# Row normalisation moved from the vector to the scalar engine, the low half of h3 moved to GpSimd, and the epilogue steps of the fourth pass re-timed

A Trainium2 kernel in raw Bass, reviewed for correctness before it was run.

## The reference

~~~python
import numpy as np
import jax
import jax.numpy as jnp
def _softmax(x, axis=-1):
    return jax.nn.softmax(x, axis=axis)
def _gelu(x):
    return jax.nn.gelu(x, approximate=True)
def _silu(x):
    return jax.nn.silu(x)
def _sigmoid(x):
    return jax.nn.sigmoid(x)
def _layernorm(x, axis=-1, eps=1e-05):
    m = jnp.mean(x, axis=axis, keepdims=True)
    v = jnp.var(x, axis=axis, keepdims=True)
    return (x - m) / jnp.sqrt(v + eps)
def _scatter_add(tgt, idx, src, axis=0):
    return tgt.at[idx].add(src)
def _segment_sum(src, seg, n):
    return jax.ops.segment_sum(src, seg, n)
kernel_name = 'mk_adj_resnorm_d2_adj_r2_e395fe'
def setup_inputs(seed: int=0):
    np.random.seed(seed)
    _w = jnp.asarray
    def _rec_inputs():
        import jax
        import jax.numpy as jnp
        _gk = jax.random.key(seed)
        x = -0.000929 + 1 * jax.random.normal(jax.random.fold_in(_gk, 1), (4096, 128), jnp.float32)
        _w = (1.0 + jnp.arange(4096, dtype=jnp.float32)) ** (-0.5)
        _w = _w / _w.mean()
        _pij = jnp.clip(0.000488281 * _w[:, None] * _w[None, :], 0.0, 1.0)
        _a = jax.random.uniform(jax.random.fold_in(_gk, 2), (4096, 4096)) < _pij
        _a = jnp.logical_or(_a, jnp.swapaxes(_a, -1, -2))
        _a = jnp.logical_or(_a, jnp.eye(4096, dtype=bool))
        _af = _a.astype(jnp.float32)
        _af = _af * jax.random.uniform(jax.random.fold_in(_gk, 3), (4096, 4096), jnp.float32, 0.05, 0.0598829)
        adj = _af
        return (x, adj)
    x, adj = _rec_inputs()
    def _L0_gnn_setup():
        import jax, jax.numpy as jnp
        import numpy as np
        N, F_DIM, H_DIM = (4096, 128, 128)
        def _gwnn_layer(features, wavelets, wavelets_inv, W, filt):
            xw = features @ W
            spec = wavelets_inv @ xw
            spec = filt[:, None] * spec
            return wavelets @ spec
        key = jax.random.key(seed)
        ks = jax.random.split(key, 7)
        inp = {'input': jax.random.normal(ks[0], (N, F_DIM), dtype=jnp.float32), 'wavelets': jax.random.normal(ks[1], (N, N), dtype=jnp.float32) / np.sqrt(N), 'wavelets_inv': jax.random.normal(ks[2], (N, N), dtype=jnp.float32) / np.sqrt(N), 'W1': jax.random.uniform(ks[3], (F_DIM, H_DIM), dtype=jnp.float32, minval=-np.sqrt(6.0 / (F_DIM + H_DIM)), maxval=np.sqrt(6.0 / (F_DIM + H_DIM))), 'f1': jax.random.uniform(ks[4], (N,), dtype=jnp.float32, minval=0.9, maxval=1.1), 'W2': jax.random.uniform(ks[5], (H_DIM, H_DIM), dtype=jnp.float32, minval=-np.sqrt(6.0 / (H_DIM + H_DIM)), maxval=np.sqrt(6.0 / (H_DIM + H_DIM))), 'f2': jax.random.uniform(ks[6], (N,), dtype=jnp.float32, minval=0.9, maxval=1.1)}
        return inp
    _L0_gnn_all = _L0_gnn_setup()
    _L0_gnn_in = {k: v for k, v in _L0_gnn_all.items() if k in ('W1', 'f1', 'W2', 'f2')}
    del _L0_gnn_all
    def _L1_gnn_setup():
        import jax, jax.numpy as jnp
        import numpy as np
        N, D_IN, D_OUT = (4096, 128, 128)
        key = jax.random.key(seed)
        k1, k2, k3, k4, k5, k6 = jax.random.split(key, 6)
        bound = 1.0 / np.sqrt(D_IN)
        return {'h1': jax.random.normal(k1, (N, D_IN), dtype=jnp.float32), 'adj': jax.random.uniform(k2, (N, N), dtype=jnp.float32), 'negadj': jax.random.uniform(k3, (N, N), dtype=jnp.float32), 'W1': jax.random.uniform(k4, (D_OUT, D_IN), jnp.float32, -bound, bound), 'W2': jax.random.uniform(k5, (D_OUT, D_IN), jnp.float32, -bound, bound), 'Wf': jax.random.uniform(k6, (D_OUT, D_IN), jnp.float32, -bound, bound)}
    _L1_gnn_all = _L1_gnn_setup()
    _L1_gnn_in = {k: v for k, v in _L1_gnn_all.items() if k in ('W1', 'W2', 'Wf')}
    del _L1_gnn_all
    return {'x': x, 'adj': adj, 'L0_gnn_W1': _L0_gnn_in['W1'], 'L0_gnn_f1': _L0_gnn_in['f1'], 'L0_gnn_W2': _L0_gnn_in['W2'], 'L0_gnn_f2': _L0_gnn_in['f2'], 'L1_gnn_W1': _L1_gnn_in['W1'], 'L1_gnn_W2': _L1_gnn_in['W2'], 'L1_gnn_Wf': _L1_gnn_in['Wf']}
def reference(x, adj, L0_gnn_W1, L0_gnn_f1, L0_gnn_W2, L0_gnn_f2, L1_gnn_W1, L1_gnn_W2, L1_gnn_Wf):
    import jax
    import jax.numpy as jnp
    def _L0_gnn_ref(input, wavelets, wavelets_inv, W1, f1, W2, f2):
        import jax, jax.numpy as jnp
        import numpy as np
        N, F_DIM, H_DIM = (4096, 128, 128)
        def _gwnn_layer(features, wavelets, wavelets_inv, W, filt):
            xw = features @ W
            spec = wavelets_inv @ xw
            spec = filt[:, None] * spec
            return wavelets @ spec
        h1 = jax.nn.relu(_gwnn_layer(input, wavelets, wavelets_inv, W1, f1))
        out = _gwnn_layer(h1, wavelets, wavelets_inv, W2, f2)
        return out
    def _L1_gnn_ref(h1, adj, negadj, W1, W2, Wf):
        import jax, jax.numpy as jnp
        import numpy as np
        N, D_IN, D_OUT = (4096, 128, 128)
        h3 = h1 @ W1.T
        h4 = h1 @ W2.T
        hf = h1 @ Wf.T
        s = jax.nn.sigmoid(-(h3 @ h4.T))
        posx = s * adj
        negx = (1.0 - s) * negadj
        return hf + posx @ hf - negx @ hf
    x = _layernorm(x + _L0_gnn_ref(x, adj, adj, L0_gnn_W1, L0_gnn_f1, L0_gnn_W2, L0_gnn_f2), axis=-1)
    x = _layernorm(x + _L1_gnn_ref(x, adj, adj, L1_gnn_W1, L1_gnn_W2, L1_gnn_Wf), axis=-1)
    return x
_drawn_inputs = setup_inputs
def setup_inputs(seed=0):
    import zlib
    import numpy as np
    out = dict(_drawn_inputs(seed))
    spreads = {}
    factors = {'L0_gnn_W1': 8.0, 'L0_gnn_f1': 8.0, 'L0_gnn_W2': 8.0, 'L0_gnn_f2': 8.0}
    for name, (base, spread) in spreads.items():
        noise = np.random.default_rng([zlib.crc32(name.encode()), seed]).standard_normal(out[name].shape)
        drawn = base * np.exp(spread * noise) if base else spread * noise
        out[name] = jnp.asarray(drawn.astype(out[name].dtype))
    for name, factor in factors.items():
        out[name] = (out[name] * factor).astype(out[name].dtype)
    return out
~~~

## The kernel before

This version passed the check below.

~~~python
import numpy as np
import concourse.bass as bass
import concourse.mybir as mybir
F32 = mybir.dt.float32
F32R = mybir.dt.float32r
ALU = mybir.AluOpType
ACT = mybir.ActivationFunctionType
P = 128
N = 4096
D = 128
IB = 512
NI = N // IB
RC = IB // P
TC = 2
TW = TC * IB
NT = N // (TC * P)
KEPT = 2
NS = NT - KEPT
LEAD = 3
RING = 7
SPLITS = 4
TANHS = 4
POOL_PASS = 3
POOL_TILES = (5, 11)
LAST = 4
EPS = 1e-5
def build(nc, adj, x_rows, x_cols, weights, filters, identity, out):
    base = nc.sbuf_base
    place = [(base + 31) // 32 * 32]
    def sb(name, free, dtype, at=None):
        if at is None:
            at = place[0]
            place[0] += -(-free * 4 // 32) * 32
        return nc.alloc_sbuf_tensor_at(name, [P, free], dtype, offset=at), at
    v = [[None, None], [None, None]]
    v[0][0], _ = sb("v_even_high", N, F32R)
    v[0][1], _ = sb("v_even_low", N, F32R)
    v[1][0], odd_at = sb("v_odd_high", N, F32R)
    v[1][1], odd_low_at = sb("v_odd_low", N, F32R)
    x_t, _ = sb("x_t", N, F32, odd_at)
    tanh_tiles, _ = sb("tanh_tiles", TANHS * TW, F32, odd_at)
    late_tiles, _ = sb("late_tiles", KEPT * TW, F32, odd_low_at)
    kept, kept_at = sb("kept", NI * KEPT * TW, F32)
    kept_r, _ = sb("kept_r", NI * KEPT * TW, F32R, kept_at)
    KB = KEPT * TW
    H4_HIGH, H4_LOW, H3, RESIDUAL = 0, IB, 2 * IB, 3 * IB
    ring, _ = sb("ring", RING * TW, F32)
    high, _ = sb("high", SPLITS * TW, F32R)
    low, _ = sb("low", SPLITS * TW, F32R)
    h3_high, _ = sb("h3_high", 2 * IB, F32R)
    h3_low, _ = sb("h3_low", 2 * IB, F32R)
    out_t, _ = sb("out_t", IB, F32)
    rows, _ = sb("rows", IB, F32)
    x1_t, _ = sb("x1_t", IB, F32)
    w, _ = sb("w", 5 * D, F32)
    filt, _ = sb("filt", 2 * NI * RC, F32)
    ident, _ = sb("ident", P, F32)
    stats, _ = sb("stats", RC * 6, F32)
    moments, _ = sb("moments", RC * 2, F32)
    variance, _ = sb("variance", RC, F32)
    rstd, _ = sb("rstd", RC, F32)
    power, _ = sb("power", RC, F32)
    assert place[0] <= nc.sbuf_usable_end, (place[0], nc.sbuf_usable_end)
    acc = nc.alloc_psum_tensor("acc", [P, 2 * IB], F32)
    score = nc.alloc_psum_tensor("score", [P, 2 * TW], F32)
    small = nc.alloc_psum_tensor("small", [P, IB], F32)
    small2 = nc.alloc_psum_tensor("small2", [P, IB], F32)
    sem = {}
    for name in (
        "weights_loaded", "late_loaded", "x_loaded", "stored",
        "tile_used", "rows_ready", "x1t_ready", "h34_ready", "score_ready",
        "high_ready", "out_t_ready", "v_high_ready", "x1t_copied", "h3_copied", "h4_high_ready",
        "h3_high_ready", "tanh_ready",
        "low_ready", "rows_taken", "v_low_ready", "stats_ready", "stats_seen", "moments_ready", "variance_ready",
        "norm_ready", "h4_low_ready", "h3_low_ready", "signed_ready",
        "power_ready", "pool_low_ready", "rstd_ready", "partial_ready", "residual_ready",
    ):
        sem[name] = nc.alloc_semaphore(name)
    ring_loaded = [nc.alloc_semaphore(f"ring_loaded{s}") for s in range(RING)]
    xt_loaded = [nc.alloc_semaphore(f"xt_loaded{g}") for g in range(NI)]
    def tile_in(t, block):
        if t < NS:
            return ring[:, (t % RING) * TW:(t % RING + 1) * TW]
        return kept[:, bass.ds(block * KB + (t - NS) * TW, TW)]
    def tile_in_last(t):
        if t < NS:
            return ring[:, (t % RING) * TW:(t % RING + 1) * TW]
        return late_tiles[:, (t - NS) * TW:(t - NS + 1) * TW]
    def split_slot(buffer, t):
        return buffer[:, (t % SPLITS) * TW:(t % SPLITS + 1) * TW]
    def tanh_slot(t):
        return tanh_tiles[:, (t % TANHS) * TW:(t % TANHS + 1) * TW]
    def bank(block):
        return acc[:, bass.ds((block % 2) * IB, IB)]
    def group(buffer, g):
        return buffer[:, bass.ds(g * IB, IB)]
    def kept_part(buffer, block, part):
        return buffer[:, bass.ds(block * KB + part, IB)]
    def chunk(c):
        return slice(c * D, (c + 1) * D)
    def weight(k):
        return w[:, k * D:(k + 1) * D]
    W1, W2, W3, W4, WF = range(5)
    def wait_tile_loaded(eng, b, t):
        eng.wait_ge(ring_loaded[t % RING], (b * 2 + (t // RING + 1)) * 16)
    def pool_tiles(q):
        return POOL_TILES if q == POOL_PASS else ()
    def wait_low(eng, q, I, t):
        if t < 0:
            I, t = I - 1, t + NT
            if isinstance(I, int) and I < 0:
                q, I = q - 1, NI - 1
        helped = pool_tiles(q)
        if t in helped:
            eng.wait_ge(sem["pool_low_ready"], I * len(helped) + (helped.index(t) + 1))
        else:
            before = NI * (NT * q - (len(POOL_TILES) if q > POOL_PASS else 0))
            eng.wait_ge(sem["low_ready"],
                        I * (NT - len(helped)) + (before + t + 1 - sum(k <= t for k in helped)))
    AHEAD = dict(evacuate=3, transpose=1, take=5, split=6, split_low=7, stats=6, moments=7, norm=9,
                 transpose2=6, x1t=9, project=8, project_out=11, project2=10, h4_low=12, hf=13,
                 hf_low=14)
    CLOSE = dict(evacuate=1, transpose=2, take=3, stats=4, moments=5, norm=6,
                 transpose2=6, x1t=7, project=7, project_out=8, project2=8, h4_low=9, hf=10,
                 hf_low=10)
    H3_SPLIT = 10
    block = nc.Block()
    block.__enter__()
    @block.sync
    def _(sp):
        def load_tile(row, t):
            nc.sync.dma_start(ring[:, (t % RING) * TW:(t % RING + 1) * TW],
                              adj[bass.ds((row * NT + t) * P, P), :]).then_inc(ring_loaded[t % RING], 16)
        def wait_slot(q, I, t):
            wait_low(sp, q, I, t - RING if t >= RING else t - RING - KEPT)
        def load_pair(buffer, offset, row):
            dst = buffer[:, bass.ds(offset, KB)].rearrange("p (t n) -> p t n", t=KEPT)
            src = adj[bass.ds((row * NT + NS) * P, KEPT * P), :].rearrange("(t p) n -> p t n", p=P)
            nc.sync.dma_start(dst, src).then_inc(sem["late_loaded"], 16)
        def load_x(I):
            nc.sync.dma_start(kept_part(kept, I, RESIDUAL),
                              x_rows[bass.ds(I * P, P), :]).then_inc(sem["x_loaded"], 16)
        def store_rows(J):
            sp.wait_ge(sem["norm_ready"], NI + J + 1)
            nc.sync.dma_start(out[bass.ds(J * P, P), :], rows[:, :]).then_inc(sem["stored"], 16)
        sp.sem_inc(sem["stored"], 16)
        nc.sync.dma_start(w[:, :], weights[:, :]).then_inc(sem["weights_loaded"], 16)
        nc.sync.dma_start(filt[:, :], filters[:, :]).then_inc(sem["weights_loaded"], 16)
        nc.sync.dma_start(ident[:, :], identity[:, :]).then_inc(sem["weights_loaded"], 16)
        def load_x_t(g):
            nc.sync.dma_start(x_t[:, g * IB:(g + 1) * IB],
                              x_cols[:, g * IB:(g + 1) * IB]).then_inc(xt_loaded[g], 16)
        load_x_t(0)
        for t in range(NS):
            if t >= RING:
                wait_low(sp, 0, 0, t - RING)
            load_tile(0, t)
            if t + 1 < NI:
                load_x_t(t + 1)
            if t == RING:
                load_pair(kept, 0, 0)
        with sp.Fori(1, NI) as I:
            for t in range(NS):
                wait_slot(0, I, t)
                load_tile(I, t)
                if t == RING:
                    sp.wait_ge(sem["late_loaded"], I * 16)
                    load_pair(kept, I * KB, I)
        for q in (1, 2):
            for t in range(NS):
                wait_slot(q, 0, t)
                load_tile(0, t)
            with sp.Fori(1, NI) as I:
                for t in range(NS):
                    wait_slot(q, I, t)
                    load_tile(I, t)
        for t in range(NS):
            wait_slot(3, 0, t)
            load_tile(0, t)
        with sp.Fori(1, NI) as I:
            for t in range(NS):
                wait_slot(3, I, t)
                load_tile(I, t)
                if t == RING:
                    wait_low(sp, 3, I, -1)
                    load_x(I - 1)
        for t in range(NS):
            if t >= RING:
                sp.wait_ge(sem["signed_ready"], t - RING + 1)
            else:
                wait_slot(LAST, 0, t)
            load_tile(0, t)
            if t == RING:
                wait_low(sp, LAST, 0, -1)
                load_x(NI - 1)
            if t == RING + 1:
                sp.wait_ge(sem["tile_used"], LAST * NI * NT)
                load_pair(late_tiles, 0, 0)
        with sp.Fori(1, NI) as I:
            for t in range(NS):
                sp.wait_ge(sem["signed_ready"],
                           I * NT + (t - RING + 1 if t >= RING else t - RING + 1 - KEPT))
                load_tile(I, t)
                if t == RING + 1:
                    sp.wait_ge(sem["signed_ready"], I * NT)
                    load_pair(late_tiles, 0, I)
                if t == NS - 2:
                    store_rows(I - 1)
        store_rows(NI - 1)
        sp.wait_ge(sem["stored"], (NI + 1) * 16)
    @block.tensor
    def _(pe):
        def project_x(g):
            pe.wait_ge(xt_loaded[g], 16)
            if g:
                pe.wait_ge(sem["v_low_ready"], g)
            for c in range(RC):
                last = nc.tensor.matmul(small[:, chunk(c)], lhsT=x_t[:, g * IB + c * P:g * IB + (c + 1) * P],
                                        rhs=weight(W1), start=True, stop=True)
            last.then_inc(sem["rows_ready"], 1)
        def product(q, I, t):
            wait_low(pe, q, I, t)
            for c in range(TC):
                J = t * TC + c
                v_high, v_low = (v[q % 2][half][:, J * D:(J + 1) * D] for half in (0, 1))
                a_high, a_low = (split_slot(buf, t)[:, c * IB:(c + 1) * IB] for buf in (high, low))
                nc.tensor.matmul(bank(I), lhsT=v_high, rhs=a_high, start=J == 0, stop=False)
                nc.tensor.matmul(bank(I), lhsT=v_high, rhs=a_low, start=False, stop=False)
                last = nc.tensor.matmul(bank(I), lhsT=v_low, rhs=a_high, start=False,
                                        stop=J == NT * TC - 1)
            last.then_inc(sem["tile_used"], 1)
        def transposed_rows(q, J):
            pe.wait_ge(sem["out_t_ready"], J + (q * NI + 1))
            if q < LAST:
                pe.wait_ge(sem["rows_taken"], J + NI * (q + 1))
            if q == 3:
                if not (isinstance(J, int) and J == 0):
                    pe.wait_ge(sem["v_low_ready"], J + NI * LAST)
            if q == LAST:
                pe.wait_ge(sem["rows_taken"], J + NI * (q + 1))
                pe.wait_ge(sem["v_low_ready"], NI * (LAST + 1))
            for c in range(RC):
                if q == 1:
                    last = nc.tensor.matmul(small[:, chunk(c)], lhsT=out_t[:, c * P:(c + 1) * P],
                                            rhs=weight(W2), start=True, stop=True)
                else:
                    last = nc.tensor.transpose(small[:, chunk(c)], out_t[:, c * P:(c + 1) * P], ident[:, :])
            last.then_inc(sem["rows_ready"], 1)
        def transposed_x1(J):
            pe.wait_ge(sem["norm_ready"], J + 1)
            for c in range(RC):
                last = nc.tensor.transpose(small2[:, c * P:(c + 1) * P], rows[:, chunk(c)], ident[:, :])
            last.then_inc(sem["x1t_ready"], 1)
        def scores_operands(J):
            pe.wait_ge(sem["x1t_copied"], J + 1)
            nc.tensor.matmul(small[:, :], lhsT=weight(W3), rhs=x1_t[:, :], start=True, stop=True)
            nc.tensor.matmul(small2[:, :], lhsT=weight(W4), rhs=x1_t[:, :],
                             start=True, stop=True).then_inc(sem["h34_ready"], 1)
        def value_rows(J):
            pe.wait_ge(sem["h3_copied"], J + 1)
            for c in range(RC):
                last = nc.tensor.matmul(small[:, chunk(c)], lhsT=x1_t[:, c * P:(c + 1) * P],
                                        rhs=weight(WF), start=True, stop=True)
            last.then_inc(sem["rows_ready"], 1)
        def epilogue(q, J, t, at):
            if t == at["transpose"]:
                transposed_rows(q, J)
            if q == 3 and t == at["transpose2"]:
                transposed_x1(J)
            if q == 3 and t == at["project"]:
                scores_operands(J)
            if q == 3 and t == at["project2"]:
                value_rows(J)
        def scores(I, t):
            if not (isinstance(I, int) and I == 0 and t < 2):
                pe.wait_ge(sem["tanh_ready"], I * NT + (t - 1))
            for c in range(TC):
                J = t * TC + c
                g, r = J // RC, J % RC
                at = g * KB + r * P
                h4_high = kept_r[:, at + H4_HIGH:at + H4_HIGH + P]
                h4_low = kept_r[:, at + H4_LOW:at + H4_LOW + P]
                z = score[:, (t % 2) * TW + c * IB:(t % 2) * TW + (c + 1) * IB]
                b_high, b_low = (buf[:, bass.ds((I % 2) * IB, IB)] for buf in (h3_high, h3_low))
                nc.tensor.matmul(z, lhsT=h4_high, rhs=b_high, start=True, stop=False)
                nc.tensor.matmul(z, lhsT=h4_high, rhs=b_low, start=False, stop=False)
                last = nc.tensor.matmul(z, lhsT=h4_low, rhs=b_high, start=False, stop=True)
            last.then_inc(sem["score_ready"], 1)
        pe.wait_ge(sem["weights_loaded"], 3 * 16)
        project_x(0)
        for t in range(NT):
            if t % TC == 0:
                if t // TC + 1 < NI:
                    project_x(t // TC + 1)
                pe.wait_ge(sem["v_low_ready"], t // TC + 1)
            product(0, 0, t)
        for q in range(LAST):
            if q:
                for t in range(NT):
                    if t % TC == 0:
                        pe.wait_ge(sem["v_low_ready"], q * NI + t // TC + 1)
                    product(q, 0, t)
                    epilogue(q - 1, NI - 1, t, AHEAD)
            with pe.Fori(0, NI - 1) as J:
                for t in range(NT):
                    product(q, J + 1, t)
                    epilogue(q, J, t, AHEAD)
        pe.wait_ge(sem["h3_low_ready"], 1)
        for t in range(LEAD):
            scores(0, t)
        for t in range(NT - LEAD):
            if (t + LEAD) % TC == 0:
                pe.wait_ge(sem["h4_low_ready"], (t + LEAD) // TC + 1)
            scores(0, t + LEAD)
            if t % TC == 0:
                pe.wait_ge(sem["v_low_ready"], LAST * NI + t // TC + 1)
            product(LAST, 0, t)
            epilogue(3, NI - 1, t, CLOSE)
        with pe.Fori(0, NI - 1) as J:
            pe.wait_ge(sem["h3_low_ready"], J + 2)
            pe.wait_ge(sem["v_low_ready"], (LAST + 1) * NI)
            for t in range(LEAD):
                scores(J + 1, t)
                product(LAST, J, NT - LEAD + t)
            for t in range(NT - LEAD):
                scores(J + 1, t + LEAD)
                product(LAST, J + 1, t)
                epilogue(LAST, J, t, CLOSE)
        for t in range(NT - LEAD, NT):
            product(LAST, NI - 1, t)
        transposed_rows(LAST, NI - 1)
    @block.scalar
    def _(act):
        def split_high(q, I, t):
            b = I + q * NI
            if q == LAST:
                act.wait_ge(sem["signed_ready"], I * NT + (t + 1))
                src = tanh_slot(t)
            elif t < NS:
                wait_tile_loaded(act, b, t)
                src = tile_in(t, I)
            else:
                if q == 0 and t == NS:
                    act.wait_ge(sem["late_loaded"], (I + 1) * 16)
                src = tile_in(t, I)
            if not (q == 0 and isinstance(I, int) and t < SPLITS):
                act.wait_ge(sem["tile_used"], b * NT + (t + 1 - SPLITS))
            nc.scalar.copy(split_slot(high, t), src).then_inc(sem["high_ready"], 1)
        def tanh_of(I, t):
            act.wait_ge(sem["score_ready"], I * NT + (t + 1))
            if not (isinstance(I, int) and I == 0 and t < TANHS):
                wait_low(act, LAST, I, t - TANHS)
            nc.scalar.activation(tanh_slot(t), score[:, (t % 2) * TW:(t % 2 + 1) * TW], ACT.Tanh,
                                 scale=-0.5).then_inc(sem["tanh_ready"], 1)
        def evacuate(q, J):
            act.wait_ge(sem["tile_used"], J * NT + (q * NI + 1) * NT)
            if not (q == 0 and isinstance(J, int) and J == 0):
                act.wait_ge(sem["rows_ready"],
                            {3: J * 2 + (NI + q * NI), LAST: J + (NI + q * NI + NI)}.get(q, J + (NI + q * NI)))
            func = ACT.Relu if q == 1 else ACT.Copy
            nc.scalar.activation(out_t[:, :], bank(J), func).then_inc(sem["out_t_ready"], 1)
        def operand_high(q, J):
            if q == 1:
                act.wait_ge(sem["rows_ready"], J + (NI + q * NI + 1))
                src = small[:, :]
            else:
                act.wait_ge(sem["rows_taken"], J + (NI + q * NI + 1))
                src = rows[:, :]
            nc.scalar.copy(group(v[(q + 1) % 2][0], J), src).then_inc(sem["v_high_ready"], 1)
        def copy_x1t(J):
            act.wait_ge(sem["x1t_ready"], J + 1)
            nc.scalar.copy(x1_t[:, :], small2[:, :]).then_inc(sem["x1t_copied"], 1)
        def copy_h34(J):
            act.wait_ge(sem["h34_ready"], J + 1)
            nc.scalar.copy(kept_part(kept, J, H3), small[:, :]).then_inc(sem["h3_copied"], 1)
            nc.scalar.copy(kept_part(kept_r, J, H4_HIGH), small2[:, :]).then_inc(sem["h4_high_ready"], 1)
        def hf_high(J):
            act.wait_ge(sem["rows_ready"], (J + 1) * 2 + LAST * NI)
            nc.scalar.copy(group(v[0][0], J), small[:, :]).then_inc(sem["v_high_ready"], 1)
        def h3_split(I, parity):
            nc.scalar.copy(h3_high[:, bass.ds(parity * IB, IB)],
                           kept_part(kept, I, H3)).then_inc(sem["h3_high_ready"], 1)
        def epilogue(q, J, t, at):
            if t == at["evacuate"]:
                evacuate(q, J)
            if q < 3 and t == (at["take"] if q == 1 else at["split"]):
                operand_high(q, J)
            if q == 3 and t == at["x1t"]:
                copy_x1t(J)
            if q == 3 and t == at["project_out"]:
                copy_h34(J)
            if q == 3 and t == at["hf"]:
                hf_high(J)
        for t in range(NT):
            if t % TC == 0:
                g = t // TC
                act.wait_ge(sem["rows_ready"], g + 1)
                nc.scalar.copy(group(v[0][0], g), small[:, :]).then_inc(sem["v_high_ready"], 1)
            split_high(0, 0, t)
        for q in range(LAST):
            if q:
                for t in range(NT):
                    split_high(q, 0, t)
                    epilogue(q - 1, NI - 1, t, AHEAD)
            with act.Fori(0, NI - 1) as J:
                for t in range(NT):
                    split_high(q, J + 1, t)
                    epilogue(q, J, t, AHEAD)
        act.wait_ge(sem["h3_copied"], 1)
        h3_split(0, 0)
        act.wait_ge(sem["tile_used"], LAST * NI * NT)
        tanh_of(0, 0)
        for t in range(NT - 1):
            tanh_of(0, t + 1)
            split_high(LAST, 0, t)
            epilogue(3, NI - 1, t, CLOSE)
            if t == H3_SPLIT:
                act.wait_ge(sem["h3_copied"], NI)
                h3_split(1, 1)
        with act.Fori(0, NI - 1) as J:
            tanh_of(J + 1, 0)
            split_high(LAST, J, NT - 1)
            for t in range(NT - 1):
                tanh_of(J + 1, t + 1)
                split_high(LAST, J + 1, t)
                epilogue(LAST, J, t, CLOSE)
                if t == H3_SPLIT:
                    h3_split((J + 2) % NI, J % 2)
        split_high(LAST, NI - 1, NT - 1)
        evacuate(LAST, NI - 1)
    @block.vector
    def _(dve):
        def split_low(q, I, t):
            if t in pool_tiles(q):
                return
            dve.wait_ge(sem["high_ready"], I * NT + (q * NI * NT + t + 1))
            src = tanh_slot(t) if q == LAST else tile_in(t, I)
            nc.vector.tensor_tensor(split_slot(low, t), src, split_slot(high, t),
                                    ALU.subtract).then_inc(sem["low_ready"], 1)
        def signed(I, t):
            if t < NS:
                wait_tile_loaded(dve, I + LAST * NI, t)
            elif t == NS:
                dve.wait_ge(sem["late_loaded"], (I + (NI + 1)) * 16)
            dve.wait_ge(sem["tanh_ready"], I * NT + (t + 1))
            nc.vector.tensor_tensor(tanh_slot(t), tanh_slot(t), tile_in_last(t),
                                    ALU.mult).then_inc(sem["signed_ready"], 1)
        def scale_rows(q, J):
            dve.wait_ge(sem["rows_ready"], J + (NI + q * NI + 1))
            if not (q == 0 and isinstance(J, int) and J == 0):
                dve.wait_ge(sem["v_high_ready"], J + NI * (q + 1))
            f = filt[:, bass.ds(J * RC + (q // 2) * NI * RC, RC)]
            nc.vector.tensor_tensor(rows[:, :].rearrange("p (c d) -> p c d", c=RC),
                                    small[:, :].rearrange("p (c d) -> p c d", c=RC),
                                    f.rearrange("p (c o) -> p c o", o=1).to_broadcast([P, RC, D]),
                                    ALU.mult).then_inc(sem["rows_taken"], 1)
        def operand_low(q, J):
            dve.wait_ge(sem["v_high_ready"], J + (NI * (q + 1) + 1))
            if q in (0, 2):
                dve.wait_ge(sem["rows_taken"], J + (NI + q * NI + 1))
            src = small if q in (1, 3) else rows
            last = nc.vector.tensor_tensor(group(v[(q + 1) % 2][1], J), src[:, :],
                                           group(v[(q + 1) % 2][0], J), ALU.subtract)
            last.then_inc(sem["v_low_ready"], 1)
            if q == 1:
                dve.wait_ge(sem["v_low_ready"], J + (NI * (q + 1) + 1))
                dve.sem_inc(sem["rows_taken"], 1)
        def add_residual(q, J):
            if q == LAST:
                dve.wait_ge(sem["rows_ready"], J + (NI + q * NI + NI + 1))
                dve.wait_ge(sem["residual_ready"], NI + 1)
                dve.wait_ge(sem["stored"], (J + 1) * 16)
            else:
                dve.wait_ge(sem["rows_ready"], J * 2 + (NI + q * NI + 1))
                dve.wait_ge(sem["x_loaded"], (J + 1) * 16)
                dve.wait_ge(sem["residual_ready"], J + 1)
            nc.vector.tensor_tensor(rows[:, :], small[:, :], kept_part(kept, J, RESIDUAL),
                                    ALU.add).then_inc(sem["rows_taken"], 1)
        def row_stats(q, J):
            dve.wait_ge(sem["rows_taken"], J + (NI + q * NI + 1))
            for c in range(RC):
                last = nc.vector.bn_stats(stats[:, c * 6:(c + 1) * 6], rows[:, chunk(c)])
            last.then_inc(sem["stats_ready"], 1)
        def row_moments(q, J):
            n = J + (NI if q == LAST else 0)
            dve.wait_ge(sem["stats_ready"], n + 1)
            dve.sem_inc(sem["stats_seen"], 1)
            for c in range(RC):
                last = nc.vector.bn_aggr(moments[:, c * 2:(c + 1) * 2], stats[:, c * 6:(c + 1) * 6])
            last.then_inc(sem["moments_ready"], 1)
            dve.wait_ge(sem["moments_ready"], n + 1)
            nc.vector.tensor_scalar(variance[:, :].rearrange("p (c o) -> p c o", o=1),
                                    moments[:, :].rearrange("p (c o) -> p c o", o=2)[:, :, 1:2],
                                    EPS, None, ALU.add).then_inc(sem["variance_ready"], 1)
        def norm(q, J):
            n = J + (NI if q == LAST else 0)
            dve.wait_ge(sem["rstd_ready"], n + 1)
            for c in range(RC):
                last = nc.vector.tensor_scalar(rows[:, chunk(c)], rows[:, chunk(c)],
                                               moments[:, c * 2:c * 2 + 1], rstd[:, c:c + 1],
                                               ALU.subtract, ALU.mult)
            last.then_inc(sem["norm_ready"], 1)
        def h4_low(J):
            dve.wait_ge(sem["h4_high_ready"], J + 1)
            nc.vector.tensor_tensor(kept_part(kept_r, J, H4_LOW), small2[:, :],
                                    kept_part(kept_r, J, H4_HIGH),
                                    ALU.subtract).then_inc(sem["h4_low_ready"], 1)
        def h3_split(I, parity, count):
            dve.wait_ge(sem["h3_high_ready"], count)
            nc.vector.tensor_tensor(h3_low[:, bass.ds(parity * IB, IB)], kept_part(kept, I, H3),
                                    h3_high[:, bass.ds(parity * IB, IB)],
                                    ALU.subtract).then_inc(sem["h3_low_ready"], 1)
        def epilogue(q, J, t, at):
            if q in (0, 2) and t == at["take"]:
                scale_rows(q, J)
            if q in (0, 2) and t == at["split_low"]:
                operand_low(q, J)
            if q == 1 and t == at["split"]:
                operand_low(q, J)
            if q >= 3 and t == at["take"]:
                add_residual(q, J)
            if q >= 3 and t == at["stats"]:
                row_stats(q, J)
            if q >= 3 and t == at["moments"]:
                row_moments(q, J)
            if q >= 3 and t == at["norm"]:
                norm(q, J)
            if q == 3 and t == at["h4_low"]:
                h4_low(J)
            if q == 3 and t == at["hf_low"]:
                operand_low(q, J)
        for t in range(NT):
            if t % TC == 0:
                g = t // TC
                dve.wait_ge(sem["v_high_ready"], g + 1)
                nc.vector.tensor_tensor(group(v[0][1], g), small[:, :], group(v[0][0], g),
                                        ALU.subtract).then_inc(sem["v_low_ready"], 1)
            split_low(0, 0, t)
        dve.wait_ge(sem["v_low_ready"], NI)
        dve.sem_inc(sem["rows_taken"], NI)
        for q in range(LAST):
            if q:
                for t in range(NT):
                    split_low(q, 0, t)
                    epilogue(q - 1, NI - 1, t, AHEAD)
            with dve.Fori(0, NI - 1) as J:
                for t in range(NT):
                    split_low(q, J + 1, t)
                    epilogue(q, J, t, AHEAD)
        h3_split(0, 0, 1)
        signed(0, 0)
        for t in range(NT - 1):
            signed(0, t + 1)
            split_low(LAST, 0, t)
            epilogue(3, NI - 1, t, CLOSE)
            if t == H3_SPLIT:
                h3_split(1, 1, 2)
        with dve.Fori(0, NI - 1) as J:
            signed(J + 1, 0)
            split_low(LAST, J, NT - 1)
            for t in range(NT - 1):
                signed(J + 1, t + 1)
                split_low(LAST, J + 1, t)
                epilogue(LAST, J, t, CLOSE)
                if t == H3_SPLIT:
                    h3_split((J + 2) % NI, J % 2, J + 3)
        split_low(LAST, NI - 1, NT - 1)
        add_residual(LAST, NI - 1)
        row_stats(LAST, NI - 1)
        row_moments(LAST, NI - 1)
        norm(LAST, NI - 1)
    @block.gpsimd
    def _(pool):
        def split_low(q, I, t):
            pool.wait_ge(sem["high_ready"], I * NT + (q * NI * NT + t + 1))
            src = tanh_slot(t) if q == LAST else tile_in(t, I)
            nc.gpsimd.tensor_tensor(split_slot(low, t), src, split_slot(high, t),
                                    ALU.subtract).then_inc(sem["pool_low_ready"], 1)
        def inverse_deviation(n):
            pool.wait_ge(sem["variance_ready"], n)
            nc.gpsimd.tensor_tensor(rstd[:, :], variance[:, :], power[:, :],
                                    ALU.pow).then_inc(sem["rstd_ready"], 1)
        def residual(J):
            pool.wait_ge(sem["v_low_ready"], J + (LAST * NI + 1))
            place = kept_part(kept, J, RESIDUAL)
            nc.gpsimd.tensor_tensor(place, rows[:, :], group(v[0][0], J),
                                    ALU.add).then_inc(sem["partial_ready"], 1)
            pool.wait_ge(sem["partial_ready"], J + 1)
            nc.gpsimd.tensor_tensor(place, place, group(v[0][1], J),
                                    ALU.add).then_inc(sem["residual_ready"], 1)
        nc.gpsimd.memset(power[:, :], -0.5).then_inc(sem["power_ready"], 1)
        pool.wait_ge(sem["power_ready"], 1)
        pool.sem_inc(sem["residual_ready"], 1)
        for t in pool_tiles(3):
            split_low(3, 0, t)
        with pool.Fori(0, NI - 1) as J:
            split_low(3, J + 1, POOL_TILES[0])
            inverse_deviation(J + 1)
            split_low(3, J + 1, POOL_TILES[1])
            residual(J)
        inverse_deviation(NI)
        residual(NI - 1)
        with pool.Fori(0, NI) as J:
            inverse_deviation(J + (NI + 1))
    block.__exit__(None, None, None)
def kernel(x, adj, L0_gnn_W1, L0_gnn_f1, L0_gnn_W2, L0_gnn_f2, L1_gnn_W1, L1_gnn_W2, L1_gnn_Wf):
    import concourse.bacc as bacc
    from concourse.bass_utils import run_bass_kernel_spmd
    x, adj = np.asarray(x), np.asarray(adj)
    tiles = adj.reshape(NI, IB, NT, TC, P).transpose(0, 2, 4, 3, 1).reshape(NI * NT * P, TW)
    arrays = {
        "adj": tiles,
        "x_rows": x.reshape(NI, RC, P, D).transpose(0, 2, 1, 3).reshape(NI * P, IB),
        "x_cols": x.T,
        "weights": np.concatenate([np.asarray(L0_gnn_W1), np.asarray(L0_gnn_W2), np.asarray(L1_gnn_W1).T,
                                   np.asarray(L1_gnn_W2).T, np.asarray(L1_gnn_Wf).T], axis=1),
        "filters": np.concatenate([np.asarray(f).reshape(N // P, P).T for f in (L0_gnn_f1, L0_gnn_f2)], axis=1),
        "identity": np.eye(P, dtype=np.float32),
    }
    arrays = {k: np.ascontiguousarray(a) for k, a in arrays.items()}
    nc = bacc.Bacc("TRN2", target_bir_lowering=False, num_devices=1)
    handles = {k: nc.dram_tensor(k, a.shape, F32, kind="ExternalInput").ap() for k, a in arrays.items()}
    out = nc.dram_tensor("out", (NI * P, IB), F32, kind="ExternalOutput").ap()
    build(nc, handles["adj"], handles["x_rows"], handles["x_cols"], handles["weights"],
          handles["filters"], handles["identity"], out)
    result = run_bass_kernel_spmd(nc, [arrays], core_ids=[0])
    got = result.results[0]["out"]
    return got.reshape(NI, P, RC, D).transpose(0, 2, 1, 3).reshape(N, D)
~~~

## The change

The change takes work off the vector engine. The layer norm becomes one ScalarE ACTIVATE per chunk, `Identity(rstd * x + shift)`, with `shift = -mean * rstd` computed on GpSimd beside the inverse deviation. GpSimd also takes over the subtraction that makes `h3_low`. The `AHEAD` and `CLOSE` tables move the later epilogue steps to later tiles so that the longer norm chain is ready when they run, and the very last norm stays on the vector engine with its own semaphore.

~~~diff
--- before.py
+++ after.py
@@ -59,8 +59,10 @@
     moments, _ = sb("moments", RC * 2, F32)
     variance, _ = sb("variance", RC, F32)
     rstd, _ = sb("rstd", RC, F32)
     power, _ = sb("power", RC, F32)
+    minus, _ = sb("minus", RC, F32)
+    shift, _ = sb("shift", RC, F32)
     assert place[0] <= nc.sbuf_usable_end, (place[0], nc.sbuf_usable_end)
     acc = nc.alloc_psum_tensor("acc", [P, 2 * IB], F32)
     score = nc.alloc_psum_tensor("score", [P, 2 * TW], F32)
     small = nc.alloc_psum_tensor("small", [P, IB], F32)
@@ -69,12 +71,12 @@
     for name in (
         "weights_loaded", "late_loaded", "x_loaded", "stored",
         "tile_used", "rows_ready", "x1t_ready", "h34_ready", "score_ready",
         "high_ready", "out_t_ready", "v_high_ready", "x1t_copied", "h3_copied", "h4_high_ready",
-        "h3_high_ready", "tanh_ready",
+        "h3_high_ready", "tanh_ready", "norm_ready",
         "low_ready", "rows_taken", "v_low_ready", "stats_ready", "stats_seen", "moments_ready", "variance_ready",
-        "norm_ready", "h4_low_ready", "h3_low_ready", "signed_ready",
-        "power_ready", "pool_low_ready", "rstd_ready", "partial_ready", "residual_ready",
+        "h4_low_ready", "signed_ready", "last_norm_ready",
+        "power_ready", "pool_low_ready", "rstd_ready", "partial_ready", "residual_ready", "h3_low_ready", "shift_ready", "minus_ready",
     ):
         sem[name] = nc.alloc_semaphore(name)
     ring_loaded = [nc.alloc_semaphore(f"ring_loaded{s}") for s in range(RING)]
     xt_loaded = [nc.alloc_semaphore(f"xt_loaded{g}") for g in range(NI)]
@@ -117,13 +119,13 @@
             before = NI * (NT * q - (len(POOL_TILES) if q > POOL_PASS else 0))
             eng.wait_ge(sem["low_ready"],
                         I * (NT - len(helped)) + (before + t + 1 - sum(k <= t for k in helped)))
     AHEAD = dict(evacuate=3, transpose=1, take=5, split=6, split_low=7, stats=6, moments=7, norm=9,
-                 transpose2=6, x1t=9, project=8, project_out=11, project2=10, h4_low=12, hf=13,
-                 hf_low=14)
-    CLOSE = dict(evacuate=1, transpose=2, take=3, stats=4, moments=5, norm=6,
-                 transpose2=6, x1t=7, project=7, project_out=8, project2=8, h4_low=9, hf=10,
-                 hf_low=10)
+                 transpose2=8, x1t=10, project=10, project_out=12, project2=12, h4_low=13, hf=15,
+                 hf_low=15)
+    CLOSE = dict(evacuate=1, transpose=2, take=4, stats=5, moments=6, norm=9,
+                 transpose2=9, x1t=10, project=10, project_out=11, project2=11, h4_low=11, hf=12,
+                 hf_low=12)
     H3_SPLIT = 10
     block = nc.Block()
     block.__enter__()
     @block.sync
@@ -205,9 +207,10 @@
                     sp.wait_ge(sem["signed_ready"], I * NT)
                     load_pair(late_tiles, 0, I)
                 if t == NS - 2:
                     store_rows(I - 1)
-        store_rows(NI - 1)
+        sp.wait_ge(sem["last_norm_ready"], 1)
+        nc.sync.dma_start(out[(NI - 1) * P:NI * P, :], rows[:, :]).then_inc(sem["stored"], 16)
         sp.wait_ge(sem["stored"], (NI + 1) * 16)
     @block.tensor
     def _(pe):
         def project_x(g):
@@ -366,8 +369,15 @@
             else:
                 act.wait_ge(sem["rows_taken"], J + (NI + q * NI + 1))
                 src = rows[:, :]
             nc.scalar.copy(group(v[(q + 1) % 2][0], J), src).then_inc(sem["v_high_ready"], 1)
+        def norm(q, J):
+            n = J + (NI if q == LAST else 0)
+            act.wait_ge(sem["shift_ready"], n + 1)
+            for c in range(RC):
+                last = nc.scalar.activation(rows[:, chunk(c)], rows[:, chunk(c)], ACT.Identity,
+                                            bias=shift[:, c:c + 1], scale=rstd[:, c:c + 1])
+            last.then_inc(sem["norm_ready"], 1)
         def copy_x1t(J):
             act.wait_ge(sem["x1t_ready"], J + 1)
             nc.scalar.copy(x1_t[:, :], small2[:, :]).then_inc(sem["x1t_copied"], 1)
         def copy_h34(J):
@@ -384,8 +394,10 @@
             if t == at["evacuate"]:
                 evacuate(q, J)
             if q < 3 and t == (at["take"] if q == 1 else at["split"]):
                 operand_high(q, J)
+            if q >= 3 and t == at["norm"]:
+                norm(q, J)
             if q == 3 and t == at["x1t"]:
                 copy_x1t(J)
             if q == 3 and t == at["project_out"]:
                 copy_h34(J)
@@ -491,26 +503,20 @@
             dve.wait_ge(sem["moments_ready"], n + 1)
             nc.vector.tensor_scalar(variance[:, :].rearrange("p (c o) -> p c o", o=1),
                                     moments[:, :].rearrange("p (c o) -> p c o", o=2)[:, :, 1:2],
                                     EPS, None, ALU.add).then_inc(sem["variance_ready"], 1)
-        def norm(q, J):
-            n = J + (NI if q == LAST else 0)
-            dve.wait_ge(sem["rstd_ready"], n + 1)
+        def norm_last():
+            dve.wait_ge(sem["rstd_ready"], 2 * NI)
             for c in range(RC):
                 last = nc.vector.tensor_scalar(rows[:, chunk(c)], rows[:, chunk(c)],
                                                moments[:, c * 2:c * 2 + 1], rstd[:, c:c + 1],
                                                ALU.subtract, ALU.mult)
-            last.then_inc(sem["norm_ready"], 1)
+            last.then_inc(sem["last_norm_ready"], 1)
         def h4_low(J):
             dve.wait_ge(sem["h4_high_ready"], J + 1)
             nc.vector.tensor_tensor(kept_part(kept_r, J, H4_LOW), small2[:, :],
                                     kept_part(kept_r, J, H4_HIGH),
                                     ALU.subtract).then_inc(sem["h4_low_ready"], 1)
-        def h3_split(I, parity, count):
-            dve.wait_ge(sem["h3_high_ready"], count)
-            nc.vector.tensor_tensor(h3_low[:, bass.ds(parity * IB, IB)], kept_part(kept, I, H3),
-                                    h3_high[:, bass.ds(parity * IB, IB)],
-                                    ALU.subtract).then_inc(sem["h3_low_ready"], 1)
         def epilogue(q, J, t, at):
             if q in (0, 2) and t == at["take"]:
                 scale_rows(q, J)
             if q in (0, 2) and t == at["split_low"]:
@@ -522,10 +528,8 @@
             if q >= 3 and t == at["stats"]:
                 row_stats(q, J)
             if q >= 3 and t == at["moments"]:
                 row_moments(q, J)
-            if q >= 3 and t == at["norm"]:
-                norm(q, J)
             if q == 3 and t == at["h4_low"]:
                 h4_low(J)
             if q == 3 and t == at["hf_low"]:
                 operand_low(q, J)
@@ -546,30 +550,25 @@
             with dve.Fori(0, NI - 1) as J:
                 for t in range(NT):
                     split_low(q, J + 1, t)
                     epilogue(q, J, t, AHEAD)
-        h3_split(0, 0, 1)
         signed(0, 0)
         for t in range(NT - 1):
             signed(0, t + 1)
             split_low(LAST, 0, t)
             epilogue(3, NI - 1, t, CLOSE)
-            if t == H3_SPLIT:
-                h3_split(1, 1, 2)
         with dve.Fori(0, NI - 1) as J:
             signed(J + 1, 0)
             split_low(LAST, J, NT - 1)
             for t in range(NT - 1):
                 signed(J + 1, t + 1)
                 split_low(LAST, J + 1, t)
                 epilogue(LAST, J, t, CLOSE)
-                if t == H3_SPLIT:
-                    h3_split((J + 2) % NI, J % 2, J + 3)
         split_low(LAST, NI - 1, NT - 1)
         add_residual(LAST, NI - 1)
         row_stats(LAST, NI - 1)
         row_moments(LAST, NI - 1)
-        norm(LAST, NI - 1)
+        norm_last()
     @block.gpsimd
     def _(pool):
         def split_low(q, I, t):
             pool.wait_ge(sem["high_ready"], I * NT + (q * NI * NT + t + 1))
@@ -579,8 +578,25 @@
         def inverse_deviation(n):
             pool.wait_ge(sem["variance_ready"], n)
             nc.gpsimd.tensor_tensor(rstd[:, :], variance[:, :], power[:, :],
                                     ALU.pow).then_inc(sem["rstd_ready"], 1)
+        def minus_mean():
+            means = moments[:, :].rearrange("p (c o) -> p c o", o=2)[:, :, 0:1]
+            nc.gpsimd.tensor_tensor(shift[:, :].rearrange("p (c o) -> p c o", o=1), means,
+                                    minus[:, :].rearrange("p (c o) -> p c o", o=1),
+                                    ALU.mult).then_inc(sem["minus_ready"], 1)
+        def shift_of(n):
+            inverse_deviation(n)
+            minus_mean()
+            pool.wait_ge(sem["rstd_ready"], n)
+            pool.wait_ge(sem["minus_ready"], n)
+            nc.gpsimd.tensor_tensor(shift[:, :], shift[:, :], rstd[:, :],
+                                    ALU.mult).then_inc(sem["shift_ready"], 1)
+        def h3_split(I, parity, count):
+            pool.wait_ge(sem["h3_high_ready"], count)
+            nc.gpsimd.tensor_tensor(h3_low[:, bass.ds(parity * IB, IB)], kept_part(kept, I, H3),
+                                    h3_high[:, bass.ds(parity * IB, IB)],
+                                    ALU.subtract).then_inc(sem["h3_low_ready"], 1)
         def residual(J):
             pool.wait_ge(sem["v_low_ready"], J + (LAST * NI + 1))
             place = kept_part(kept, J, RESIDUAL)
             nc.gpsimd.tensor_tensor(place, rows[:, :], group(v[0][0], J),
@@ -588,21 +604,26 @@
             pool.wait_ge(sem["partial_ready"], J + 1)
             nc.gpsimd.tensor_tensor(place, place, group(v[0][1], J),
                                     ALU.add).then_inc(sem["residual_ready"], 1)
         nc.gpsimd.memset(power[:, :], -0.5).then_inc(sem["power_ready"], 1)
-        pool.wait_ge(sem["power_ready"], 1)
+        nc.gpsimd.memset(minus[:, :], -1.0).then_inc(sem["power_ready"], 1)
+        pool.wait_ge(sem["power_ready"], 2)
         pool.sem_inc(sem["residual_ready"], 1)
         for t in pool_tiles(3):
             split_low(3, 0, t)
         with pool.Fori(0, NI - 1) as J:
             split_low(3, J + 1, POOL_TILES[0])
-            inverse_deviation(J + 1)
+            shift_of(J + 1)
             split_low(3, J + 1, POOL_TILES[1])
             residual(J)
-        inverse_deviation(NI)
+        h3_split(0, 0, 1)
+        shift_of(NI)
+        h3_split(1, 1, 2)
         residual(NI - 1)
-        with pool.Fori(0, NI) as J:
-            inverse_deviation(J + (NI + 1))
+        with pool.Fori(0, NI - 1) as J:
+            shift_of(J + (NI + 1))
+            h3_split((J + 2) % NI, J % 2, J + 3)
+        inverse_deviation(2 * NI)
     block.__exit__(None, None, None)
 def kernel(x, adj, L0_gnn_W1, L0_gnn_f1, L0_gnn_W2, L0_gnn_f2, L1_gnn_W1, L1_gnn_W2, L1_gnn_Wf):
     import concourse.bacc as bacc
     from concourse.bass_utils import run_bass_kernel_spmd
~~~

## The check

The check is the build for the chip, then a run in the instruction-level simulator with its race detector on. The run must end, and the outputs must be finite and agree with the reference within bounds. The ways it can end:

A. it passes
B. a data race: two accesses to the same memory (SBUF, PSUM or DRAM) that nothing orders, a PSUM bank conflict among them
C. a semaphore race: a wait that different increments can meet, or an increment or clear that is not ordered with a wait and can change what the wait sees
D. deadlock or hang: instructions wait on each other for ever, whether the build finds the cycle, the simulator stops, or the run times out
E. NaN or inf turns up in an output or on the way
F. wrong values: finite, but they differ from the reference by more than the check allows
G. a read of memory that was never written or still holds another tile's data, or an access out of bounds
H. the build refuses the kernel: no space, an operand or instruction that the hardware rules do not allow, or a check of the builder such as low-precision accumulation
I. the chip stops the program with an error

## The review, before the run

**Schedule against program order on ScalarE (least trust).** `CLOSE` moves `project_out` from 8 to 11, while `H3_SPLIT = 10` is unchanged. ScalarE's opening loop of the last pass is also unchanged. After `epilogue(3, NI - 1, t, CLOSE)` it runs, at `t == H3_SPLIT`, `act.wait_ge(sem["h3_copied"], NI)` and then `h3_split(1, 1)`.

- The only increment of `h3_copied` is in `copy_h34`, on ScalarE itself. No `sem_inc` touches it.
- The pass-3 loop `act.Fori(0, NI - 1)` runs `copy_h34(0..6)` at AHEAD `project_out=12`, which gives 7.
- The eighth, `copy_h34(7)`, runs in the CLOSE epilogue at t = 11.
- At t = 10 ScalarE therefore waits for 8 with the count at 7, and the missing increment stands later in its own instruction stream. The old `project_out=8` put it two tiles earlier.

The rest follows. TensorE issues `scores_operands(7)` at t = 10, then at t = 11 waits for `h4_low_ready` 8, which needs `h4_high_ready` 8 from the same `copy_h34(7)`. VectorE needs further tanh tiles. GpSimd waits for `h3_high_ready` 2. No engine can release ScalarE.

**Is t = 10 reached?** The pass-3 chain works under the new AHEAD:
- Moments come on VectorE at 7 and `shift_of` on GpSimd after tile 5.
- The norm runs on ScalarE at 9, and TensorE's `transposed_x1` at 8 waits for it. ScalarE at 9 needs only product 5 (`t + 1 - SPLITS`).
- x1t and project are at 10, project_out and project2 at 12, h4_low at 13, hf and hf_low at 15. Each wait is met by an engine that can still advance.

In CLOSE, evacuate 1, transpose 2, take 4, stats 5, moments 6, norm 9 and x1t 10 also resolve. GpSimd passes `h3_split(0, 0, 1)` once ScalarE has issued its first split, then runs `shift_of(NI)`.

**Races before that point.**
- `shift` and `rstd`: GpSimd writes them and ScalarE reads them after `shift_ready`. The next write follows norm_ready, transposed_x1, hf_low's `v_low_ready`, and GpSimd's own wait in `residual`. Safe.
- `moments`: read by `minus_mean` after `variance_ready`, which VectorE issues only after waiting on `moments_ready`. The next `bn_aggr` follows `residual_ready`. Safe.
- Same-engine GpSimd dependencies: `shift_of` waits on both `rstd_ready` and `minus_ready` before its in-place multiply. `power_ready` is waited to 2 for the two memsets.
- `rows`: ScalarE rewrites it after `bn_stats` has finished (`stats_ready`, then the variance chain). TensorE reads it after `norm_ready`, and `add_residual` waits for `residual_ready`.
- `small` and `small2`: the waits on `x1t_copied`, `h3_copied` and `v_low_ready` still separate writers and readers.
- `h3_low`: GpSimd's write follows `h3_high_ready`, which ScalarE issues after a `score_ready` past the previous user of that parity.

**Counts.** `rstd_ready` totals NI + (NI-1) + 1 = 16, which `norm_last` expects. ScalarE gives `norm_ready` 15 increments, and the last store uses `last_norm_ready`. `stored` ends at (NI+1)*16. `h3_low_ready` meets J+2 in each trip. These totals would balance if the stall were absent.

**Space and build.** The two new tiles take 64 bytes. The layout is about 210,464 bytes against the roughly 208 KiB the Trainium skill's SBUF page gives as usable. The operands are fp32 `[P, 1]` SBUF pointers, which ACTIVATE takes. GpSimd touches no PSUM.

**Numerics.** `rstd*x - mean*rstd` in fp32 is close enough to the subtract-then-multiply form.

Chances: A 2%, B 2%, C 1%, D 93%, E 0.5%, F 0.5%, G 0.5%, H 0.5%, I 0%.
Forecast: D

## The result

The version deadlocked.

~~~text
DeadlockException: Deadlock detected!
simulate(): machine quiescent with 12 timeline(s) still parked — deadlock:
  core 0 I-2612: parked on SemWait { wait: SyncWait { sync_type: semaphore, id: 125, ant_name: Some("h4_low_ready"), wait_mode: sem_ge_imm, wait_value: Some(8), wait_reg: None }, receive_overhead_ns: 12 }
  core 0 I-3882: parked on SemWait { wait: SyncWait { sync_type: semaphore, id: 113, ant_name: Some("h3_copied"), wait_mode: sem_ge_imm, wait_value: Some(8), wait_reg: None }, receive_overhead_ns: 8 }
  core 0 I-3884: parked on DeviceAcquire { device: Engine { engine: Activation, component: WAIT_STAGE }, role: OTHER, parts: DeviceParts { mask: 65535, mode: 0 } }
  core 0 I-4862: parked on SemWait { wait: SyncWait { sync_type: semaphore, id: 116, ant_name: Some("tanh_ready"), wait_mode: sem_ge_imm, wait_value: Some(13), wait_reg: None }, receive_overhead_ns: 7 }
  core 0 I-4864: parked on DeviceAcquire { device: Engine { engine: DVE, component: WAIT_STAGE }, role: OTHER, parts: DeviceParts { mask: 65535, mode: 0 } }
  core 0 I-4866: parked on DeviceAcquire { device: Engine { engine: DVE, component: WAIT_STAGE }, role: OTHER, parts: DeviceParts { mask: 65535, mode: 0 } }
  core 0 I-4868: parked on DeviceAcquire { device: Engine { engine: DVE, component: WAIT_STAGE }, role: OTHER, parts: DeviceParts { mask: 65535, mode: 0 } }
  core 0 I-5176: parked on SemWait { wait: SyncWait { sync_type: semaphore, id: 115, ant_name: Some("h3_high_ready"), wait_mode: sem_ge_imm, wait_value: Some(2), wait_reg: None }, receive_overhead_ns: 35 }
  core 0 I-5178: parked on DeviceAcquire { device: Engine { engine: Pool, component: WAIT_STAGE }, role: OTHER, parts: DeviceParts { mask: 65535, mode: 0 } }
  core 0 I-5180: parked on DeviceAcquire { device: Engine { engine: Pool, component: WAIT_STAGE }, role: OTHER, parts: DeviceParts { mask: 65535, mode: 0 } }
  core 0 I-5182: parked on DeviceAcquire { device: Engine { engine: Pool, component: WAIT_STAGE }, role: OTHER, parts: DeviceParts { mask: 65535, mode: 0 } }
  core 0 I-5311: parked on SemWait { wait: SyncWait { sync_type: semaphore, id: 126, ant_name: Some("signed_ready"), wait_mode: sem_ge_reg, wait_value: None, wait_reg: Some("SP_tmp_1036") }, receive_overhead_ns: 0 }
  Core 0: ACT waits for an instruction of its own.
  The program has branches, so an instruction said to be still to come may never run.
  Core 0: ACT is stuck at I-3882 (TensorCopy, kernel.py:391): h3_copied (Sem113) is 7 and must be >= 8. ACT I-3890 (TensorCopy, kernel.py:385) would add 1, but comes 5 instructions after this wait, on the same engine.
[cut]
~~~

## The repair

A later version passed the same check. Against the failing version:

~~~diff
--- before.py
+++ after.py
@@ -427,7 +427,7 @@
             split_high(LAST, 0, t)
             epilogue(3, NI - 1, t, CLOSE)
             if t == H3_SPLIT:
-                act.wait_ge(sem["h3_copied"], NI)
+                act.wait_ge(sem["h3_copied"], 2)
                 h3_split(1, 1)
         with act.Fori(0, NI - 1) as J:
             tanh_of(J + 1, 0)
~~~

## Why

**The lines.** The fault is in ScalarE's opening loop of the last pass. `CLOSE` moves `project_out` from 8 to 11. `H3_SPLIT = 10` and the wait under it, `act.wait_ge(sem["h3_copied"], NI)`, stay as they were.

**ScalarE's code order.** The body at t = 10 runs `tanh_of(0, 11)`, `split_high(LAST, 0, 10)`, the epilogue with `copy_x1t(7)`, then the wait for `h3_copied` 8 and `h3_split(1, 1)`. The body at t = 11 runs `tanh_of(0, 12)`, `split_high(LAST, 0, 11)` and `copy_h34(7)`. The waiter therefore comes first, and the increment it needs comes later on the same engine.

**The count.** Only `copy_h34` increments `h3_copied`. The `q = 3` loop `act.Fori(0, NI - 1)` (the fourth pass) runs seven trips, so the count at the wait is 7. The tool reports the same: "h3_copied (Sem113) is 7 and must be >= 8", with the missing increment "5 instructions after this wait, on the same engine". Before the change, `copy_h34(7)` stood at t = 8, ahead of the wait.

**The other parked engines.**
- VectorE waits for `tanh_ready` 13. That is `signed(0, 12)` at its t = 11. ScalarE has issued tanh 0 to 11, which is 12, and the next comes after its stuck wait.
- TensorE waits for `h4_low_ready` 8. Solving `(t + LEAD) // TC + 1` = 8 with an even `t + LEAD` gives t = 11. That increment comes from VectorE's `h4_low(7)`, which stands behind `signed(0, 12)` and itself needs `copy_h34(7)`.
- GpSimd waits for `h3_high_ready` 2, which is the increment of the stuck `h3_split(1, 1)`.
- SP waits on `signed_ready`, which VectorE no longer raises. The value is held in a register and is not printed.

All of them follow from ScalarE's wait. The `DeviceAcquire` lines are parked on the wait stages of ScalarE, VectorE and GpSimd, where a wait is already held.

**The repair.** The one changed line lowers the wait from `NI` to 2. This is a cure. `h3_split(1, 1)` reads `kept_part(kept, 1, H3)`, which `copy_h34(1)` writes. That is the second increment, made in the second trip of the `q = 3` loop, so the wait can be met in program order and still covers the bytes read.

The old value also stood in front of the later `h3_split((J + 2) % NI, J % 2)` reads, which have no wait of their own. They remain ordered. `hf_high(7)` at t = 12 waits for `rows_ready` 48, whose last increment comes from `value_rows(7)`. That step waits for `h3_copied` 8. ScalarE has thus seen block 7's copy finish, through TensorE, before its last-pass loop begins. The repaired version passed with the race detector on.

**What has no part in it.** The repair leaves everything else as it was: the norm on ScalarE, `shift_of`, `minus_mean` and `h3_split` on GpSimd, `last_norm_ready`, the two new tiles and the other entries of `AHEAD` and `CLOSE`. All of these are in the version that passed.

**Not settled.** Setting `H3_SPLIT` to 11 would also place the split after `copy_h34(7)`, since the epilogue comes first in the body, but it would also shift the split in the last-pass loop (not run). The message does not show which trip SP had reached.

## On a chip

It would hang a chip as well: ScalarE's queue is strict FIFO by the Trainium skill's page on PSUM, so the copy that raises the semaphore cannot overtake the wait in front of it. The skill's page on debugging hangs names an unsatisfiable set of semaphore waits as a cause of kernel-level hangs. No run on a chip is shown.

## The review in hindsight

The review named the fault and chose the right letter. The deciding step was to set the moved table entry against a constant that the diff does not touch: "`CLOSE` moves `project_out` from 8 to 11, while `H3_SPLIT = 10` is unchanged." It then found the only producer of `h3_copied`, saw that it sits on the waiting engine, and counted seven increments from the `q = 3` loop against a wait for eight. The tool reports exactly that count.

It also checked that t = 10 can be reached, by walking the new `AHEAD` and `CLOSE` chains. That matters because an earlier stall would have produced a different message. The knock-on waits it listed for TensorE, VectorE and GpSimd all appear in the tool's list.

The places it called safe (the `shift`, `rstd`, `moments` and `rows` hand-overs, the totals and the space) are borne out by the repaired version, which keeps them all and passes.

## What to carry to other kernels

When a change re-times steps through a table of positions, compare every moved step with the fixed positions in the same loop, including lines the diff does not show. For a wait on a semaphore that only the waiting engine raises, count the increments that precede it in that engine's own code; if they fall short, no other engine can help. If such a wait is lowered, check that the new count still covers the data read behind it, and that later reads which relied on the larger count are still ordered some other way.
